# A change to a kernel

A Trainium2 kernel in raw Bass. Each change is traced through the code before it is run; then its result is given, and at the end why.

## The inputs

From the reference program:

~~~python
kernel_name = 'mk_metaformer_d1_conv_nchw512_r2_ff7dfa'
~~~

The reference program's inputs, by name, type and shape:

~~~text
x: float32 [4, 256, 32, 32]
L0_conv_gn_gamma: float32 [256]
L0_conv_gn_beta: float32 [256]
L0_conv_qkv_w: float32 [768, 256, 16]
L0_conv_qkv_b: float32 [768]
L0_conv_proj_w: float32 [256, 256, 5]
L0_conv_proj_b: float32 [256]
~~~

## The kernel

This version passes the check below. Parts that the changes do not touch are left out, as marked.

~~~python
from contextlib import ExitStack
import concourse.bass as bass
from concourse import mybir
F32 = mybir.dt.float32
F16 = mybir.dt.float16
I32 = mybir.dt.int32
ALU = mybir.AluOpType
ACT = mybir.ActivationFunctionType
X = mybir.AxisListType.X
ABSMAX = bass.bass_isa.ReduceOp.absmax
P = 128
NB, T, C = 4, 1024, 256
CT = C // P
HALF = T // 2
TAPS, PTAPS = 16, 5
PH_TAPS = TAPS // 2
# ... lines 17 to 19 left out
PAIRS, TILES = 2, 3
STEPS = PAIRS * NB
# ... lines 22 to 24 left out
SEQW = HALF + PH_TAPS
# ... lines 26 to 31 left out
def build(nc, x_tok, w_qkv, b_qkv, gamma, beta, w_proj, b_proj, ident_in, group_in, ramp_in, out_tok):
    with ExitStack() as ctx:
# ... lines 34 to 40 left out
        U = sb("U", [P, 2, CT, NB, 3, SEQW], F16)
# ... lines 42 to 48 left out
        eo = arena[:, 0:CT * 2 * SEQW].rearrange("p (c r w) -> p c r w", c=CT, r=2)
        diff = arena[:, CT * 2 * SEQW:2 * CT * 2 * SEQW].rearrange("p (d c w) -> p d c w", d=2, c=CT)
# ... lines 51 to 60 left out
        ln = sb("ln", [P, NB, 8, 2], F32)
        st = sb("st", [P, 8, 6], F32)
        gs = sb("gs", [P, CT, 4], F32)
        gn = sb("gn", [P, CT, 4], F32)
# ... lines 65 to 68 left out
        am = sb("am", [P, 8], F32)
# ... lines 70 to 81 left out
        PWN = PAIRS * PTAPS * C
        pws = Wf[:, 0:2 * PWN].bitcast(F32)
        pw = Wf[:, 2 * PWN:4 * PWN].rearrange("p (l a k o) -> p l a k o", l=2, a=PAIRS, k=PTAPS)
        WT = 2 * CT * 3 * PH_TAPS * P
        BUF = 2 * 2 * 8 * C
        pbb = Wf[:, 4 * PWN:4 * PWN + 2 * C].bitcast(F32)
        xf = Wf[:, WT:WT + BUF].bitcast(F32).rearrange("p (n i c) -> p n i c", n=2, i=8)
        base = Wf[:, 2 * WT - BUF // 2:2 * WT + BUF // 2].bitcast(F32).rearrange("p (n i c) -> p n i c", n=2, i=8)
        x1, ob = (Uf[:, q * BUF:(q + 1) * BUF].bitcast(F32).rearrange("p (n i c) -> p n i c", n=2, i=8) for q in range(2))
        small = Uf[:, 2 * BUF:2 * BUF + 2240].bitcast(F32)
        zz = small[:, 0:512].rearrange("p (i c) -> p i c", i=8)
# ... lines 93 to 97 left out
        alpha = sb("alpha", [P, STEPS], F32)
        nmr = sb("nmr", [P, NB, 8], F32)
        pwsc = sb("pwsc", [P, 2], F32)
# ... lines 101 to 103 left out
        psV = ps("psV", [P, HALF])
        names = """par_in pads x_in0 x_in1 z_done zv_done zT_done gstat_done gmm_done ab_done eo_done diff_done uhi_done
            ulo_done ln_sq ln_var gn_var gn_sq ws_in0 ws_in1 wam_done war_done wsc_done wsum_done whi_done wlo_done
# ... lines 107 to 113 stand in the diff
            def __init__(self, eng, name, run, per_run, start=None):
                self.eng, self.sem, self.per_run, self.n = eng, S[name], per_run, 0
                self.start = run * per_run if start is None else start
            def done(self, ins):
                ins.then_inc(self.sem, 1)
                self.n += 1
            def wait(self):
                self.eng.wait_ge(self.sem, self.start + self.n)
            def step(self, ins):
                self.done(ins)
                self.wait()
            def end(self):
                assert self.n == self.per_run, (self.sem, self.n, self.per_run)
        def pow2(ch, src, k, scale, inverse):
# ... lines 128 to 130 left out
            ch.done(v.tensor_scalar(scale.bitcast(I32), bits[:, 0:1], -1.0, (254 + k) * EXP23, ALU.mult, ALU.add))
            ch.step(v.tensor_scalar(inverse.bitcast(I32), bits[:, 0:1], 1.0, -k * EXP23, ALU.mult, ALU.add))
        def rstd(ch, eng, var, eps, out, sq_asked, sq_done, runs):
# ... lines 134 to 137 left out
            v.tensor_scalar(n, var, eps, None, ALU.add).then_inc(S[sq_asked], 1)
# ... lines 139 to 142 left out
            ch.step(v.tensor_scalar(s, s, -0.5, 1.5, ALU.mult, ALU.add))
            ch.step(v.tensor_tensor(out, q, s, ALU.mult))
        WSTAGES = ("wmax0", "wmax1", "wscale", "wsum0", "wsum1", "wsum2", "wsum3", "w00", "w01", "w10", "w11")
        def tile_weights(m, slots):
            return [(slot, (kind, m)) for slot, kind in zip(slots, WSTAGES)]
        def table(*lists):
            t = {}
            for slot, entry in sorted(sum(lists, []), key=lambda e: e[0]):
                t.setdefault(slot, []).append(entry)
            return t
# ... lines 153 to 175 stand in the diff
            for i in range(8):
# ... lines 177 to 188 stand in the diff
        def wait(eng, name, value):
            if not (is_int(value) and value <= 0):
                eng.wait_ge(S[name], value)
        def pa(n, p):
            return p - 1 if is_int(n) and n % NB == 0 else p
        def ba(n, b):
            return (n - 1) % NB if is_int(n) else b - 1
        block = ctx.enter_context(nc.Block())
        @block.sync
        def _(sp):
# ... lines 199 to 222 left out
            sp.wait_ge(S["conv_done"], 9 * STEPS - 6)
            sp.dma_start(pws, w_proj).then_inc(S["pws_in"], 16)
            sp.dma_start(pbb, b_proj.to_broadcast([P, C])).then_inc(S["pw_in"], 16)
            sp.wait_ge(S["conv_done"], 9 * STEPS - 3)
            for b in range(NB):
                if b >= 2:
                    sp.wait_ge(S["base_done"], b - 1)
                sp.dma_start(xf[:, b % 2, :, :].rearrange("p (j r) c -> p j (r c)", r=2), xv[b]) \
                    .then_inc(S[f"xf_in{b % 2}"], 16)
            for run, (b, i, n) in enumerate(RUNS):
                sp.wait_ge(S["o_done"], run + 1)
                sp.dma_start(ov[b][:, i // 2:(i + n) // 2], ob[:, b % 2, i:i + n, :].rearrange("p (j r) c -> p j (r c)", r=2)) \
                    .then_inc(S[f"out_sent{b % 2}"], 16)
            sp.wait_ge(S["out_sent0"], 16 * 2)
            sp.wait_ge(S["out_sent1"], 16 * 3)
# ... lines 238 to 244 stand in the diff
                if kind.startswith("wsum"):
                    for h in range(int(kind[4]) * SUMS // 4, (int(kind[4]) + 1) * SUMS // 4):
                        c, t = h // (SUMS // CT), h % (SUMS // CT) * SUM_TAPS
                        wait(pool, "wlo_done", PARTS * k + h - 1 if h >= 2 else PARTS * (k - 1) + SUMS)
                        pool.wait_ge(S[f"ws_in{c}"], 16 * (k + 1))
                        g.tensor_tensor(wsum[:, h % 2], wst[:, c, 0, t:t + SUM_TAPS], wst[:, c, 1, t:t + SUM_TAPS],
                                        ALU.add).then_inc(S["wsum_done"], 1)
# ... lines 252 to 257 stand in the diff
                            .then_inc(S["diff_done"], 1)
                    def low(q):
                        if q:
                            pool.wait_ge(S["diff_done"], 2 * k + q)
                            pool.wait_ge(S["ulo_done"], 3 * k + q)
                        pool.wait_ge(S["eo_done"], 4 * k + 2)
                        pool.wait_ge(S["uhi_done"], 3 * k + q + 1)
                        g.tensor_tensor(U[:, 1, :, k, q, 0:SEQW - 1], seq[q], U[:, 0, :, k, q, 0:SEQW - 1],
                                        ALU.subtract).then_inc(S["ulo_done"], 1)
                    if k:
                        low(0)
                    difference(0)
                    difference(1)
                    low(1)
                    low(2)
                if kind == "pads":
                    pool.wait_ge(S["wlo_done"], 6 * PARTS)
                    for p in range(PAIRS):
# ... lines 276 to 285 stand in the diff
                    pool.wait_ge(S["c_z"], k + 1)
                    g.tensor_tensor(base[:, k % 2], base[:, k % 2], pbb[:, :].rearrange("p (o c) -> p o c", o=1)
                                    .to_broadcast([P, 8, C]), ALU.add).then_inc(S["base_done"], 1)
            def amax(run):
                pool.wait_ge(S["yam_done"], run + 1)
                g.tensor_tensor(am[:, 6:7], am[:, 2:3], ramp[:, 1, 1:2], ALU.mult)
                pool.drain()
                g.partition_all_reduce(amr[:, 2:3], am[:, 6:7], P, ABSMAX).then_inc(S["yar_done"], 1)
            pool.wait_ge(S["bam_done"], 1)
            g.partition_all_reduce(amr[:, 1:2], am[:, 1:2], P, ABSMAX).then_inc(S["bar_done"], 1)
            g.memset(eo[:, :, :, 0:LEFT], 0.0).then_inc(S["pads"], 1)
            g.memset(eo[:, :, :, LEFT + HALF:SEQW], 0.0).then_inc(S["pads"], 1)
            for kind in START["gpsimd"]:
# ... lines 299 to 306 stand in the diff
                        amax(3 * n)
                    if i == 12:
                        amax(3 * n + 1)
            step(0, False, 0)
            with pool.Fori(1, NB - 1) as n:
                step(n, True)
            step(NB - 1, True, NB - 1)
            step(NB, True, NB)
            with pool.Fori(NB + 1, STEPS - 1) as n:
                step(n, True)
# ... lines 317 to 335 stand in the diff
                          bias=ab[:, c, 1:2], scale=ab[:, c, 0:1]).then_inc(S["eo_done"], 1)
                if kind == "ln":
                    sqrt("ln_var", "ln_sq", k + 1, 8)
                    act.wait_ge(S["z_nm"], k + 1)
                    for i in range(ZA if k == 0 else 8):
                        a(xs[:, k % 2, i, :], xs[:, k % 2, i, :], ACT.Identity, bias=nmr[:, k, i:i + 1],
                          scale=ln[:, k, i, 1:2]).then_inc(S["z_done"], 1)
                if kind == "gn":
                    sqrt("gn_var", "gn_sq", k + 1, CT)
                    act.wait_ge(S["ab_done"], k + 1)
                    act.wait_ge(S["pads"], 2)
                    wait(act, "ulo_done", 3 * k)
                    wait(act, "diff_done", 2 * k)
                    phase(0)
                    act.wait_ge(S["eo_done"], 4 * k + 2)
                    a(U[:, 0, :, k, 0, 0:SEQW - 1], eo[:, :, 0, 1:SEQW], ACT.Copy).then_inc(S["uhi_done"], 1)
                if kind == "phase":
                    phase(1)
                if kind == "split":
                    for d in range(2):
# ... lines 356 to 361 stand in the diff
                        act.wait_ge(S["conv_done"], 27 + 3 * j + 1 + ("ws", "w0", "w1").index(kind[:2]))
                scale = wsc[:, 0, k:k + 1]
                if kind.startswith("wsum"):
                    for h in range(int(kind[4]) * SUMS // 4, (int(kind[4]) + 1) * SUMS // 4):
                        act.wait_ge(S["wsum_done"], SUMS * k + h + 1)
                        c, t = h // (SUMS // CT), h % (SUMS // CT) * SUM_TAPS
                        a(W[:, j, 0, c, 0, t:t + SUM_TAPS], wsum[:, h % 2], ACT.Copy, scale=scale) \
                            .then_inc(S["whi_done"], 1)
                if kind in ("w00", "w01", "w10", "w11"):
                    q, c = int(kind[1]), int(kind[2])
                    a(W[:, j, 0, c, 1 + q], wst[:, c, q], ACT.Copy, scale=scale).then_inc(S["whi_done"], 1)
            def qk_hi(run, hd, part):
# ... lines 374 to 408 stand in the diff
                        vt = psT[:, :].rearrange("p (s h c) -> p s h c", s=8, h=2)
                        a(vT[:, :, 0, 0:D], vt[:, :, 0, :], ACT.Copy, scale=vscale[:, 0:1]).then_inc(S["vh_done"], 1)
                        a(vT[:, :, 1, D:P], vt[:, :, 1, :], ACT.Copy, scale=vscale[:, 0:1]).then_inc(S["vh_done"], 1)
                    if attn and 1 <= i <= UNITS:
# ... lines 413 to 416 left out
                        a(probT[:, 0, :, u % 4 * P:(u % 4 + 1) * P], psT[:, :].rearrange("p (s t) -> p s t", s=8),
                          ACT.Copy).then_inc(S["ph_done"], 1)
                    if attn and i < UNITS:
# ... lines 420 to 423 left out
                        a(prob, psS[:, :], ACT.Exp, bias=smx[:, 1:2], scale=esc[:, hd, 0:1],
                          accum_out=smx[:, 2:3]).then_inc(S["e_done"], 1)
                    if conv and i in (2, 8, 14):
                        j = i // 6
                        act.wait_ge(S["conv_done"], 9 * n + 3 * j + 1)
                        wait(act, "y1_done", 3 * n + j)
                        a(m_sb[:, :], bank[0][:, :], ACT.Identity, bias=qb[:, 3 * p + j:3 * p + j + 1],
                          scale=isc[:, 3 * p + j:3 * p + j + 1]).then_inc(S["m_done"], 1)
# ... lines 432 to 434 left out
                    if attn and i in (5, 9, 13, 17):
# ... lines 436 to 439 left out
                        a(hbuf[R:R + D, 0, :], psV[O:O + D, :], ACT.Copy, scale=2.0 ** -PROB_BITS) \
                            .then_inc(S["ht_done"], 1)
                        act.wait_ge(S["hs_done"], 4 * k + gi + 1)
                        a(H[pa(n, p)][R:R + D, 0, ba(n, b), r, 1:1 + HALF], hbuf[R:R + D, 1, :], ACT.Copy) \
                            .then_inc(S["hh_done"], 1)
# ... lines 445 to 452 stand in the diff
            with act.Fori(1, NB - 1) as n:
                step(n, 0, n, True, True)
            step(NB - 1, 0, NB - 1, True, True, NB - 1)
            step(NB, 1, 0, True, True, NB)
            with act.Fori(NB + 1, STEPS - 1) as n:
                step(n, 1, n - NB, True, True)
            step(STEPS - 1, 1, NB - 1, True, True, STEPS - 1)
            step(STEPS, 2, 0, True, False)
        @block.tensor
        def _(pe):
            mm, tr = nc.tensor.matmul, nc.tensor.transpose
            batch_reg = pe.alloc_register("batch")
            def fresh(b):
                if is_int(b):
# ... lines 467 to 469 left out
            def z_transpose(b):
                wait(pe, "eo_done", 4 * b)
# ... lines 472 to 485 left out
            def project(b, i, p):
                q, (j, r) = 8 * b + i, (i // 2, i % 2)
# ... lines 488 to 494 stand in the diff
                elif q < 3:
                    pe.wait_ge(S[("m_done", "y0_done", "y1_done")[q]], 3 * STEPS)
                else:
                    pe.wait_ge(S["pj_used"], q - 2)
                for t in range(PTAPS):
                    d = r + t - 2
                    col = 1 + d // 2 + j * P
                    for hl, wl in ((0, 0), (0, 1), (1, 0)):
                        last = mm(bank[q % 3][:, p * C:(p + 1) * C], H[p][:, hl, b, d % 2, col:col + P],
                                  pw[:, wl, p, t, :], start=(t == 0 and hl + wl == 0),
                                  stop=(t == PTAPS - 1 and hl == 1), skip_group_check=True)
                if p == PAIRS - 1:
                    last.then_inc(S["pj_done"], 1)
# ... lines 508 to 514 stand in the diff
                            group_mean(e)
                    if attn and i in (5, 9, 13, 17):
                        gi = (i - 5) // 4
# ... lines 518 to 526 left out
                                          stop=(s + l == 8))
                        last.then_inc(S["pv_done"], 1)
                    if attn and 1 <= i <= UNITS:
# ... lines 530 to 535 stand in the diff
                        for s in range(8):
                            last = tr(psT[:, s * P:(s + 1) * P], prob[:, s * P:(s + 1) * P], ident[:, :])
                        last.then_inc(S["t_done"], 1)
# ... lines 539 to 549 left out
                    if conv:
                        q = i // 2
                        j, kind = q // 3, q % 3
# ... lines 553 to 560 stand in the diff
                        bb = fresh(b)
                        for t in range(PH_TAPS):
                            for wl, ul in ((0, 0), (0, 1), (1, 0)):
# ... lines 564 to 568 left out
                    if not conv:
                        for kind, e, *tile in LATE.get(i, []):
                            if kind == "tile":
                                project(e, *tile)
                if conv:
# ... lines 574 to 576 left out
                    else:
                        pe.wait_ge(S["eo_done"], 4 * NB)
# ... lines 579 to 594 left out
        def _(dve):
            v = nc.vector
            def layer_norm_stats(ch, src, dst):
                for i in range(8):
                    ch.done(v.bn_stats(st[:, i, :], src[:, i, :]))
                ch.wait()
                for i in range(8):
                    ch.done(v.bn_aggr(dst[:, i, :], st[:, i, :]))
                ch.wait()
            def layer_norm(b):
# ... lines 605 to 611 left out
                if b == 0:
                    dve.wait_ge(S["z_nm"], 1)
                    for i in range(ZA, 8):
                        v.tensor_scalar(xs[:, 0, i, :], xs[:, 0, i, :], ln[:, 0, i, 1:2], nmr[:, 0, i:i + 1], ALU.mult,
                                        ALU.add).then_inc(S["zv_done"], 1)
            group_chains = [Chain(dve, "c_g", b, 19) for b in range(NB)]
            def group_stats(b):
# ... lines 619 to 623 left out
                ch.wait()
                for c in range(CT):
                    ch.done(v.bn_aggr(gs[:, c, 0:2], st[:, 2 * c:2 * c + 2, :].rearrange("p a b -> p (a b)")))
                ch.wait()
                ch.step(v.tensor_tensor(gs[:, :, 2], gs[:, :, 0], gs[:, :, 0], ALU.mult))
                v.tensor_tensor(gs[:, :, 1], gs[:, :, 1], gs[:, :, 2], ALU.add).then_inc(S["gstat_done"], 1)
            def group_norm(b):
                ch = group_chains[b]
                dve.wait_ge(S["gmm_done"], b + 1)
                ch.step(v.tensor_copy(gn[:, :, 0:2].rearrange("p c k -> p k c"),
                                      psV[:, 0:2 * CT].rearrange("p (k c) -> p k c", k=2)))
                ch.step(v.tensor_tensor(gn[:, :, 2], gn[:, :, 0], gn[:, :, 0], ALU.mult))
                ch.step(v.tensor_tensor(gn[:, :, 3], gn[:, :, 1], gn[:, :, 2], ALU.subtract))
                rstd(ch, dve, gn[:, :, 3], 1e-5, gn[:, :, 1], "gn_var", "gn_sq", b + 1)
                ch.step(v.tensor_tensor(gn[:, :, 1], gn[:, :, 1], par[:, 0, :], ALU.mult))
                ch.step(v.tensor_tensor(gn[:, :, 2], gn[:, :, 0], gn[:, :, 1], ALU.mult))
                ch.step(v.tensor_tensor(gn[:, :, 2], par[:, 1, :], gn[:, :, 2], ALU.subtract))
                wait(dve, "eo_done", 4 * b)
                ch.done(v.tensor_scalar(ab[:, :, 0], gn[:, :, 1], usc[:, 0:1], None, ALU.mult))
                v.tensor_scalar(ab[:, :, 1], gn[:, :, 2], usc[:, 0:1], None, ALU.mult).then_inc(S["ab_done"], 1)
                ch.end()
            def weights(kind, m):
                j = m % 3
                if kind in ("wmax0", "wmax1"):
                    c = int(kind[4])
                    dve.wait_ge(S[f"ws_in{c}"], 16 * (m + 1))
                    v.tensor_reduce(am[:, 4 + c:5 + c], wst[:, c].rearrange("p s k o -> p (s k o)"), X, ALU.max,
                                    apply_absolute_value=True).then_inc(S["c_m"], 1)
                if kind == "wscale":
                    ch = Chain(dve, "c_w", m, 4)
                    dve.wait_ge(S["c_m"], 2 * (m + 1))
                    v.tensor_tensor(am[:, 0:1], am[:, 4:5], am[:, 5:6], ALU.max).then_inc(S["wam_done"], 1)
                    dve.wait_ge(S["war_done"], m + 1)
                    pow2(ch, amr[:, 0:1], WK, wsc[:, 0, m:m + 1], wsc[:, 1, m:m + 1])
                    v.tensor_tensor(isc[:, m:m + 1], wsc[:, 1, m:m + 1], usc[:, 1:2], ALU.mult) \
                        .then_inc(S["wsc_done"], 1)
                    ch.end()
                if kind.startswith("wsum"):
                    for h in range(int(kind[4]) * SUMS // 4, (int(kind[4]) + 1) * SUMS // 4):
                        c, t = h // (SUMS // CT), h % (SUMS // CT) * SUM_TAPS
                        dve.wait_ge(S["whi_done"], PARTS * m + h + 1)
                        v.scalar_tensor_tensor(W[:, j, 1, c, 0, t:t + SUM_TAPS], wsum[:, h % 2],
                                               wsc[:, 0, m:m + 1], W[:, j, 0, c, 0, t:t + SUM_TAPS],
                                               ALU.mult, ALU.subtract).then_inc(S["wlo_done"], 1)
                if kind in ("w00", "w01", "w10", "w11"):
                    q, c = int(kind[1]), int(kind[2])
# ... lines 670 to 676 stand in the diff
                    group_stats(k)
                if kind == "gn":
                    group_norm(k)
                if kind == "low":
# ... lines 681 to 688 stand in the diff
                dve.wait_ge(S["yar_done"], run + 1)
                if j == 0:
# ... lines 691 to 698 left out
            def finish_y(n, p, j):
# ... lines 700 to 702 left out
                v.scalar_tensor_tensor(y[:, HALF:T], bank[2][:, :], isc[:, 3 * p + j:3 * p + j + 1], m_sb[:, :], ALU.mult,
                                       ALU.add).then_inc(S["y1_done"], 1)
                dve.wait_ge(S["y1_done"], 3 * n + j + 1)
                dve.wait_ge(S["y0_done"], 3 * n + j + 1)
                v.tensor_reduce(am[:, 2:3], y[:, :], X, ALU.max, apply_absolute_value=True).then_inc(S["yam_done"], 1)
            def qk_lo(run, hd, runs):
                ch = Chain(dve, "c_k", runs, 3)
                dve.wait_ge(S["qk_hi"], 2 * runs + 2)
                ch.done(v.scalar_tensor_tensor(stack[D:P, hd, 0, :], yqk[0:D, :], ysc[0:D, 0:1], stack[0:D, hd, 0, :],
                                               ALU.mult, ALU.subtract))
                ch.step(v.scalar_tensor_tensor(stack[D:P, hd, 2, :], yqk[D:P, :], ysc[D:P, 0:1], stack[D:P, hd, 1, :],
                                               ALU.mult, ALU.subtract))
# ... lines 715 to 717 left out
            def tile_stats(b, i):
                dve.wait_ge(S["pj_used"], 8 * b + i + 1)
                v.bn_stats(xst[:, b % 2, i, :], x1[:, b % 2, i, :]).then_inc(S["bn_done"], 1)
            def project(b, i):
                q = 8 * b + i
                ch = Chain(dve, "c_x", q, 1)
                if i == 0:
                    dve.wait_ge(S["base_done"], b + 1)
                    wait(dve, "ob_done", 8 * (b - 1))
                dve.wait_ge(S["pj_done"], q + 1)
                x = x1[:, b % 2, i, :]
                ch.step(v.scalar_tensor_tensor(x, bank[q % 3][:, 0:C], alpha[:, b:b + 1], base[:, b % 2, i, :],
                                               ALU.mult, ALU.add))
                v.scalar_tensor_tensor(x, bank[q % 3][:, C:2 * C], alpha[:, NB + b:NB + b + 1], x, ALU.mult, ALU.add) \
                    .then_inc(S["pj_used"], 1)
                ch.end()
# ... lines 734 to 742 stand in the diff
                score, found = tail[:, 0:3, 0:count], tail[:, 3:6, 0:count]
                mark, shl, shr, a1, a2 = (tail[:, 6 + q, 0:count] for q in range(5))
                whole = [taili[:, q, 0:count] for q in range(7)]
                hots = hot[:, 0:count, :]
# ... lines 747 to 762 stand in the diff
                    dve.wait_ge(S["bn_done"], 8 * b + i0 + count)
                    for i in range(i0, i0 + count):
                        ch.done(v.bn_aggr(ln[:, b, i, :], xst[:, b % 2, i, :]))
                    ch.wait()
                if kind == "norm":
# ... lines 768 to 779 stand in the diff
                        ch.step(v.tensor_reduce(tail[:, w, 0:count], hots, X, ALU.max))
                    ch.step(v.tensor_scalar(found, score, -1.0, 16.0, ALU.mult, ALU.add))
                    ch.step(v.scalar_tensor_tensor(found, score, 0.5, found, ALU.is_gt, ALU.mult))
                if kind == "shift":
                    value, by, left, right, both, low_digit, high_digit = whole
                    for q, c in ((mark, 0), (shl, 39), (shr, 40)):
                        ch.done(v.tensor_scalar(q, zz[:, 0:count, c], 0.5, None, ALU.is_gt))
                    ch.done(v.scalar_tensor_tensor(value, found[:, 1, :], 16.0, found[:, 0, :], ALU.mult, ALU.add))
                    ch.step(v.tensor_copy(by, found[:, 2, :]))
                    ch.done(v.tensor_tensor(a1, mark, shl, ALU.mult))
                    ch.done(v.tensor_tensor(left, value, by, ALU.logical_shift_left))
                    ch.step(v.tensor_tensor(right, value, by, ALU.logical_shift_right))
                    ch.done(v.tensor_tensor(mark, mark, a1, ALU.subtract))
                    ch.step(v.tensor_scalar(left, left, 255, None, ALU.bitwise_and))
                    ch.done(v.tensor_tensor(shl, left, a1, ALU.mult))
                    ch.step(v.tensor_tensor(a2, mark, shr, ALU.mult))
                    ch.step(v.tensor_tensor(shr, right, a2, ALU.mult))
                    ch.done(v.tensor_tensor(both, shl, shr, ALU.add))
# ... lines 798 to 800 left out
                if kind == "mark":
                    digit = tail[:, 11:13, 0:count]
                    for q in range(2):
                        ch.done(v.scalar_tensor_tensor(digit[:, q, :], whole[5 + q], 1.0, a1, ALU.add, ALU.mult))
                    ch.wait()
                    ch.step(v.tensor_scalar(digit, digit, -1.0, None, ALU.add))
                    dve.wait_ge(S["ob_done"], 8 * b + i0 + count)
                    for q, off in enumerate((64, 72)):
                        ch.step(v.tensor_tensor(hots, ramp[:, 1:2, :].to_broadcast([P, count, 16]),
                                                digit[:, q, :].rearrange("p (i o) -> p i o", o=1)
                                                .to_broadcast([P, count, 16]), ALU.is_equal))
                        w = ob[:, b % 2, tiles, off:off + 16]
                        last = v.scalar_tensor_tensor(w, hots, 2.0, w, ALU.mult, ALU.add)
                        if q == 0:
                            ch.step(last)
                        else:
                            last.then_inc(S["o_done"], 1)
                    ch.end()
# ... lines 819 to 826 stand in the diff
                        dve.wait_ge(S["s_done"], 16 * k + u + 1)
                        ch.step(v.reduce_max(smx[:, 0:1], psS[:, :], X))
                        v.tensor_scalar(smx[:, 1:2], smx[:, 0:1], esc[:, hd, 1:2], None, ALU.mult) \
                            .then_inc(S["nb_done"], 1)
                    if attn and i == 0:
                        vt = psT[:, :].rearrange("p (s h c) -> p s h c", s=8, h=2)
                        dve.wait_ge(S["vh_done"], 2 * k + 2)
                        for hd in range(2):
                            v.scalar_tensor_tensor(vT[:, :, hd, D * (1 - hd):D * (2 - hd)], vt[:, :, hd, :], vscale[:, 0:1],
                                                   vT[:, :, hd, D * hd:D * (hd + 1)], ALU.mult, ALU.subtract) \
                                .then_inc(S["vl_done"], 1)
                    if attn and 1 <= i <= UNITS:
                        u = i - 1
                        dve.wait_ge(S["ph_done"], 16 * k + u + 1)
                        v.tensor_tensor(probT[:, 1, :, u % 4 * P:(u % 4 + 1) * P],
                                        psT[:, :].rearrange("p (s t) -> p s t", s=8),
                                        probT[:, 0, :, u % 4 * P:(u % 4 + 1) * P], ALU.subtract) \
# ... lines 844 to 856 left out
                    if conv and i in (4, 10, 16):
# ... lines 858 to 860 left out
                        if j == 0:
                            wait(dve, "vt_done", n)
                        else:
                            wait(dve, "qk_hi", 4 * n + 2 * (j - 1))
                        y = yv if j == 0 else yqk
                        v.scalar_tensor_tensor(y[:, 0:HALF], bank[1][:, :], isc[:, 3 * p + j:3 * p + j + 1], m_sb[:, :],
                                               ALU.mult, ALU.add).then_inc(S["y0_done"], 1)
# ... lines 868 to 873 left out
                    if attn and i in (5, 9, 13, 17):
# ... lines 875 to 879 left out
                        v.scalar_tensor_tensor(hbuf[R:R + D, 1, :], psV[R:R + D, :], 2.0 ** -PROB_BITS,
                                               hbuf[R:R + D, 0, :], ALU.mult, ALU.add).then_inc(S["hs_done"], 1)
                        dve.wait_ge(S["hh_done"], 4 * k + gi + 1)
                        v.tensor_tensor(Hb[R:R + D, 1, ba(n, b), r, 1:1 + HALF], hbuf[R:R + D, 1, :],
# ... lines 884 to 892 stand in the diff
            ch = Chain(dve, "c_b", 0, 6)
            ch.done(v.tensor_reduce(am[:, 4:5], par[:, 0, :], X, ALU.max, apply_absolute_value=True))
            ch.step(v.tensor_reduce(am[:, 5:6], par[:, 1, :], X, ALU.max, apply_absolute_value=True))
            v.tensor_scalar(am[:, 1:2], am[:, 4:5], (8.0 * T) ** 0.5, am[:, 5:6], ALU.mult, ALU.add) \
# ... lines 897 to 900 left out
            for kind in START["vector"][1:]:
                extra(kind, 0)
            step(0, 0, 0, False, True, 0)
            with dve.Fori(1, NB - 1) as n:
                step(n, 0, n, True, True)
            step(NB - 1, 0, NB - 1, True, True, NB - 1)
            step(NB, 1, 0, True, True, NB)
            with dve.Fori(NB + 1, STEPS - 1) as n:
                step(n, 1, n - NB, True, True)
            step(STEPS - 1, 1, NB - 1, True, True, STEPS - 1)
# ... lines 911 to 940 left out
        args.append(nc.dram_tensor(name, a.shape, mybir.dt.from_np(a.dtype), kind="ExternalInput").ap())
# ... lines 942 to 946 left out
~~~

## The check

Each version is built for the chip and then run in the instruction-level simulator with its race detector on. The run must end, and the outputs must be finite and agree with the reference within bounds. A version can fail by a data race, a semaphore race, a deadlock, NaN or inf, wrong values, a read of memory that it has not written, or a refusal by the build. The simulator fills memory that was never written with NaN and refuses most reads of bytes that still belong to an earlier tile. The race detector takes semaphore waits and drains, with what follows from them, as order. Queue order serves between TensorE's matmuls and transposes, except in the row-tile case below; on another engine it does not order a compute instruction's write after an earlier compute instruction's read, whatever the distance. It also counts as data races, when nothing orders them, two engines on one PSUM bank and 32-partition quadrant, reads included; two matmuls from different row tiles of one tiling mode into one bank and quadrant; and two Pool instructions in which different Q7 cores both read or both write the same 16 partitions, the cores being counted from each operand's start partition. A wait on an engine's compute instruction covers its earlier compute instructions. Most reads of SBUF or PSUM bytes last written under another tensor's name are refused, padding included.

## Change 1, to the kernel above

~~~diff
--- before.py
+++ after.py
@@ -107,7 +107,7 @@
             bam_done bar_done conv_done m_done y0_done y1_done yam_done yar_done ysc_done
             s_done nb_done e_done pn_done t_done ph_done pl_done pv_done ht_done hs_done hh_done hl_done z_nm bn_done pws_in
             vt_done vh_done vl_done qk_hi qk_done pw_in pwam_done pwar_done pwsc_done pwhi_done pw_done
-            xf_in0 xf_in1 xf_used zf_done base_done pj_done pj_used f_var f_sq f_nm ob_done o_done out_sent0 out_sent1
+            xf_in0 xf_in1 xf_used zf_done base_done pj_done pj_used f_var f_sq f_nm zz_done ob_done o_done out_sent0 out_sent1
             c_a c_b c_g c_m c_w c_u c_y c_s c_k c_x c_f c_p c_z""".split()
         S = {n: sem(n) for n in names}
         class Chain:
@@ -153,23 +153,26 @@
         def batch_input(b, *slots):
             return [(slot, (kind, b)) for slot, kind in zip(slots, ("ln", "zT", "gstat", "gmm", "gn", "phase", "split"))]
         EXTRA = {
-            0: table(batch_input(1, 0, 4, 4, 7, 7, 7, 7), tile_weights(1, (1, 1, 1, 2, 2, 2, 2, 2, 2, 2, 2)),
-                     batch_input(2, 7, 10, 10, 12, 12, 12, 12), tile_weights(2, (8, 8, 8, 9, 9, 9, 9, 9, 9, 9, 9)),
-                     batch_input(3, 12, 14, 14, 16, 16, 16, 16)),
-            3: table(tile_weights(3, (1, 3, 4, 5, 5, 5, 5, 6, 7, 8, 8)), tile_weights(4, (9, 10, 11, 11, 11, 12, 12, 15, 16, 16, 17))),
-            4: table(tile_weights(5, (2, 3, 4, 4, 4, 5, 5, 6, 7, 8, 9)), [(10, ("pads", 0))]),
-            STEPS - 1: {8: [("pwmax", 0)], 11: [("pw", 0)], 15: [("base", 0)]},
+            0: table(batch_input(1, 0, 4, 4, 7, 7, 7, 10), tile_weights(1, (1, 1, 1, 2, 2, 2, 2, 2, 2, 2, 2)),
+                     batch_input(2, 6, 10, 10, 12, 12, 12, 14), tile_weights(2, (8, 8, 8, 9, 9, 9, 9, 9, 9, 9, 9)),
+                     batch_input(3, 11, 15, 15, 16, 16, 16, 17)),
+            3: table(tile_weights(3, (1, 4, 5, 6, 6, 7, 7, 8, 9, 10, 10)), tile_weights(4, (12, 14, 14, 16, 16, 17, 17))),
+            4: table(list(zip((1, 3, 3, 4), [(kind, 4) for kind in WSTAGES[7:]])),
+                     tile_weights(5, (6, 7, 7, 8, 8, 9, 10, 11, 12, 12, 14)), [(15, ("pads", 0))]),
+            STEPS - 1: {8: [("pwmax", 0)], 10: [("pwscale", 0)], 11: [("pw", 0)], 12: [("pw", 1)],
+                        **{15 + q // 2: [("base", 0, 4 * (q // 2)), ("base", 0, 4 * (q // 2) + 2)] for q in (0, 2)}},
         }
-        START = {"vector": ("ln", "wmax0", "wmax1", "gstat", "wscale", "gn", "wsum0", "low", "wsum1", "wsum2", "wsum3",
-                            "w00", "w01", "w10", "w11"),
+        START = {"vector": ("ln", "wmax0", "wmax1", "gstat", "wscale", "gn", "wsum0", "low", "wsum1", "split", "wsum2",
+                            "wsum3", "w00", "w01", "w10", "w11"),
                  "scalar": ("ln", "wsum0", "gn", "wsum1", "phase", "wsum2", "wsum3", "w00", "w01", "split", "w10", "w11"),
                  "gpsimd": ("wscale", "wsum0", "wsum1", "wsum2", "wsum3", "split")}
         RUNS = ((0, 0, 8), (1, 0, 8), (2, 0, 8), (3, 0, 4), (3, 4, 4))
         LATE = {}
         def late(slot, kind, b, *more):
             LATE.setdefault(slot, []).append((kind, b) + more)
-        for b, slot in ((1, 1), (2, 8), (3, 14)):
-            late(slot, "base", b)
+        for b, slots in ((1, (1, 2, 3, 3)), (2, (7, 8, 9, 9)), (3, (13, 13, 14, 15))):
+            for q, slot in enumerate(slots):
+                late(slot, "base", b, 2 * q)
         LEFT_OVER = 3
         BESIDE = 3 * 16 - LEFT_OVER
         for b in range(NB):
@@ -177,12 +180,15 @@
                 for p in range(PAIRS):
                     h = 16 * b + 2 * i + p
                     late(h * (UNITS + 1) // BESIDE if h < BESIDE else SLOTS - 1 if b < 3 else SLOTS + i, "tile", b, i, p)
-        late_slots = {"stats": (7, 13, 19, 22, 25), "norm": (8, 14, 19, 22, 25), "ob": (8, 14, 19, 22, 25),
-                      "zz": (9, 15, 20, 22, 25), "find": (9, 15, 20, 23, 25), "shift": (10, 16, 21, 24, 25),
-                      "mark": (11, 17, 21, 24, 25)}
-        for run in range(len(RUNS)):
-            for kind, slots in late_slots.items():
-                late(slots[run], kind, run)
+        late_slots = {"stats": (6, 14, 19, 22, 25), "norm": (6, 14, 19, 22, 25), "zz": (7, 15, 19, 22, 25),
+                      "find": (8, 18, 20, 23, 25), "shift": (11, 18, 20, 24, 25), "mark": (12, 19, 21, 24, 25)}
+        ob_slots = ((7, 8, 9, 10), (15, 16, 16, 17), (19, 19, 19, 19), (22, 22), (25, 25))
+        for run, (_, i0, _) in enumerate(RUNS):
+            for kind in ("stats", "norm", "zz", "find", "shift"):
+                late(late_slots[kind][run], kind, run)
+            for q, slot in enumerate(ob_slots[run]):
+                late(slot, "ob", run, i0 + 2 * q)
+            late(late_slots["mark"][run], "mark", run)
         LAST = max(LATE) + 1
         def is_int(v):
             return isinstance(v, int)
@@ -238,7 +244,7 @@
         @block.gpsimd
         def _(pool):
             g = nc.gpsimd
-            def extra(kind, k):
+            def extra(kind, k, tile=None):
                 if kind == "wscale":
                     pool.wait_ge(S["wam_done"], k + 1)
                     g.partition_all_reduce(amr[:, 0:1], am[:, 0:1], P, ABSMAX).then_inc(S["war_done"], 1)
@@ -252,6 +258,8 @@
                 if kind == "split":
                     seq = (eo[:, :, 0, 1:SEQW], diff[:, 0, :, 0:SEQW - 1], diff[:, 1, :, 0:SEQW - 1])
                     def difference(d):
+                        if k in (0, NB - 1):
+                            return
                         pool.wait_ge(S["eo_done"], 4 * (k + 1))
                         wait(pool, "ulo_done", 3 * k)
                         g.tensor_tensor(seq[1 + d], eo[:, :, 1, d:d + SEQW - 1], seq[0], ALU.subtract) \
@@ -276,10 +284,10 @@
                         for e in (0, HW - 1):
                             g.memset(H[p][:, :, :, :, e:e + 1].rearrange("p a b r w -> p (a b r) w"), 0.0) \
                                 .then_inc(S["pads"], 1)
-                if kind == "pw":
+                if kind == "pwscale":
                     pool.wait_ge(S["pwam_done"], 1)
                     g.partition_all_reduce(amr[:, 3:4], am[:, 3:4], P, ABSMAX).then_inc(S["pwar_done"], 1)
-                if kind == "base":
+                if kind == "base" and tile == 6:
                     pool.wait_ge(S["pw_in"], 16)
                     pool.wait_ge(S["zf_done"], 8 * (k + 1))
                     g.tensor_tensor(base[:, k % 2], base[:, k % 2], xf[:, k % 2], ALU.add).then_inc(S["c_z"], 1)
@@ -299,8 +307,8 @@
                 extra(kind, 0)
             def step(n, attn, more=None):
                 for i in range(SLOTS):
-                    for kind, k in EXTRA.get(more, {}).get(i, []):
-                        extra(kind, k)
+                    for entry in EXTRA.get(more, {}).get(i, []):
+                        extra(*entry)
                     if attn and i == 0:
                         amax(3 * n - 1)
                     if i == 6:
@@ -317,19 +325,26 @@
             step(STEPS - 1, True, STEPS - 1)
             amax(3 * STEPS - 1)
             for i in range(LAST):
-                for kind, b, *_ in LATE.get(i, []):
+                for kind, b, *tile in LATE.get(i, []):
                     if kind == "base":
-                        extra(kind, b)
+                        extra(kind, b, *tile)
+                    if kind == "zz":
+                        pool.wait_ge(S["f_nm"], b + 1)
+                        wait(pool, "o_done", b)
+                        run, (b, i0, count) = b, RUNS[b]
+                        for t in range(count):
+                            g.tensor_scalar(zz[:, t, :], x1[:, b % 2, i0 + t, 0:64], ln[:, b, i0 + t, 1:2],
+                                            nmr[:, b, i0 + t:i0 + t + 1], ALU.mult, ALU.add).then_inc(S["zz_done"], 1)
         @block.scalar
         def _(act):
             a = nc.scalar.activation
             def sqrt(asked, done, runs, width):
                 act.wait_ge(S[asked], runs)
                 a(nt[:, 1, 0:width], nt[:, 0, 0:width], ACT.Sqrt).then_inc(S[done], 1)
-            def extra(kind, k):
+            def extra(kind, k, tile=None):
                 j = k % 3
                 if kind in ("pw", "base"):
-                    last_stage(kind, k)
+                    last_stage(kind, k, tile)
                 def phase(r):
                     for c, src in ((0, psS), (1, psT)):
                         a(eo[:, c, r, LEFT:LEFT + HALF], src[:, r * HALF:(r + 1) * HALF], ACT.Identity,
@@ -356,6 +371,8 @@
                         act.wait_ge(S["diff_done"], 2 * k + d + 1)
                         a(U[:, 0, :, k, 1 + d, 0:SEQW - 1], diff[:, d, :, 0:SEQW - 1], ACT.Copy) \
                             .then_inc(S["uhi_done"], 1)
+                    if k == NB - 1:
+                        act.wait_ge(S["ulo_done"], 3 * k + 1)
                 if kind.startswith("wsum") or kind in ("w00", "w01", "w10", "w11"):
                     act.wait_ge(S["wsc_done"], k + 1)
                     if k >= 3:
@@ -374,35 +391,36 @@
                 act.wait_ge(S["ysc_done"], run + 1)
                 R = part * D
                 a(stack[R:R + D, hd, part, :], yqk[R:R + D, :], ACT.Copy, scale=ysc[R:R + D, 0:1]).then_inc(S["qk_hi"], 1)
-            def last_stage(kind, b):
+            def last_stage(kind, b, tile=None):
                 if kind == "pw":
                     act.wait_ge(S["pwsc_done"], 1)
-                    a(pw[:, 0].rearrange("p a k o -> p (a k o)"), pws, ACT.Copy, scale=pwsc[:, 0:1]) \
-                        .then_inc(S["pwhi_done"], 1)
+                    a(pw[:, 0, b].rearrange("p k o -> p (k o)"), pws[:, b * PWN // 2:(b + 1) * PWN // 2], ACT.Copy,
+                      scale=pwsc[:, 0:1]).then_inc(S["pwhi_done"], 1)
                 if kind == "base":
-                    act.wait_ge(S[f"xf_in{b % 2}"], 16 * (b // 2 + 1))
-                    if b == 1:
+                    if tile == 0:
+                        act.wait_ge(S[f"xf_in{b % 2}"], 16 * (b // 2 + 1))
+                    if tile == 0 and b == 1:
                         act.wait_ge(S["conv_done"], 9 * STEPS)
-                    if b >= 2:
+                    if tile == 0 and b >= 2:
                         act.wait_ge(S["pj_used"], 8 * (b - 1))
-                    for i in range(8):
+                    for i in (tile, tile + 1):
                         a(base[:, b % 2, i, :], xf[:, b % 2, i, :], ACT.Identity, bias=nmr[:, b, i:i + 1],
                           scale=ln[:, b, i, 1:2]).then_inc(S["zf_done"], 1)
                 if kind == "norm":
                     sqrt("f_var", "f_sq", b + 1, RUNS[b][2])
                 if kind == "ob":
                     act.wait_ge(S["f_nm"], b + 1)
-                    b, i0, count = RUNS[b]
+                    b = RUNS[b][0]
                     if b >= 2:
                         act.wait_ge(S[f"out_sent{b % 2}"], 16)
-                    for i in range(i0, i0 + count):
+                    for i in (tile, tile + 1):
                         a(ob[:, b % 2, i, :], x1[:, b % 2, i, :], ACT.Identity, bias=nmr[:, b, i:i + 1],
                           scale=ln[:, b, i, 0:1]).then_inc(S["ob_done"], 1)
             def step(n, p, b, attn, conv, more=None):
                 k = n - 1
                 for i in range(SLOTS if conv else LAST):
-                    for kind, e in EXTRA.get(more, {}).get(i, []):
-                        extra(kind, e)
+                    for entry in EXTRA.get(more, {}).get(i, []):
+                        extra(*entry)
                     if attn and i == 0:
                         act.wait_ge(S["vt_done"], k + 1)
                         act.wait_ge(S["ysc_done"], 3 * k + 1)
@@ -445,8 +463,8 @@
                     if conv and i in (13, 14):
                         qk_hi(3 * n + 1, 0, i - 13)
                     if not conv:
-                        for kind, e, *_ in LATE.get(i, []):
-                            last_stage(kind, e)
+                        for entry in LATE.get(i, []):
+                            last_stage(*entry[:3])
             for kind in START["scalar"]:
                 extra(kind, 0)
             step(0, 0, 0, False, True, 0)
@@ -488,7 +506,7 @@
                 if i == 0 and p == 0:
                     pe.wait_ge(S["hl_done"], 4 * (NB + b + 1))
                 if q == 0 and p == 0:
-                    pe.wait_ge(S["pw_done"], 1)
+                    pe.wait_ge(S["pw_done"], PAIRS)
                     pe.wait_ge(S["pads"], 6)
                 if p:
                     pass
@@ -508,7 +526,7 @@
             def step(n, p, b, attn, conv, more=None):
                 k = n - 1
                 for i in range(SLOTS if conv else LAST):
-                    for kind, e in EXTRA.get(more, {}).get(i, []):
+                    for kind, e, *_ in EXTRA.get(more, {}).get(i, []):
                         if kind == "zT":
                             z_transpose(e)
                         if kind == "gmm":
@@ -530,6 +548,7 @@
                         u = i - 1
                         pe.wait_ge(S["pn_done"], 16 * k + u + 1)
                         if u == 0:
+                            pe.wait_ge(S["ulo_done"], 3 * NB)
                             pe.wait_ge(S["vl_done"], 2 * k + 2)
                         else:
                             pe.wait_ge(S["pl_done"], 16 * k + u)
@@ -553,8 +572,10 @@
                         if i % 2 == 0:
                             wait(pe, ("m_done", "y0_done", "y1_done")[kind], 3 * n + j)
                             pe.wait_ge(S["wlo_done"], PARTS * (3 * p + j) + SUMS + 2 * kind - (SUMS // 2 if more == 0 and i == 0 else 0))
-                            if i == 0 or more == 0 and i <= 4:
-                                pe.wait_ge(S["ulo_done"], kind + 1 if more == 0 else 3 * NB)
+                            if more == 0 and i <= 4:
+                                pe.wait_ge(S["ulo_done"], kind + 1)
+                            elif i == 0 and is_int(p) and p == 0:
+                                pe.wait_ge(S["ulo_done"], 3 * n + 3)
                         if more == 0 and i == 1:
                             pe.wait_ge(S["wlo_done"], SUMS)
                         c = i % 2
@@ -670,7 +691,13 @@
                     dve.wait_ge(S["whi_done"], PARTS * m + SUMS + 2 * q + c + 1)
                     v.scalar_tensor_tensor(W[:, j, 1, c, 1 + q], wst[:, c, q], wsc[:, 0, m:m + 1],
                                            W[:, j, 0, c, 1 + q], ALU.mult, ALU.subtract).then_inc(S["wlo_done"], 1)
-            def extra(kind, k):
+            def extra(kind, k, tile=None):
+                if kind == "split" and k in (0, NB - 1):
+                    dve.wait_ge(S["eo_done"], 4 * (k + 1))
+                    wait(dve, "ulo_done", 3 * k)
+                    for d in range(2):
+                        v.tensor_tensor(diff[:, d, :, 0:SEQW - 1], eo[:, :, 1, d:d + SEQW - 1], eo[:, :, 0, 1:SEQW],
+                                        ALU.subtract).then_inc(S["diff_done"], 1)
                 if kind == "ln":
                     layer_norm(k)
                 if kind == "gstat":
@@ -681,8 +708,10 @@
                     dve.wait_ge(S["uhi_done"], 1)
                     v.tensor_tensor(U[:, 1, :, 0, 0, 0:SEQW - 1], eo[:, :, 0, 1:SEQW], U[:, 0, :, 0, 0, 0:SEQW - 1],
                                     ALU.subtract).then_inc(S["ulo_done"], 1)
-                if kind in ("pwmax", "pw"):
+                if kind in ("pwmax", "pwscale"):
                     last_stage(kind, k)
+                if kind == "pw":
+                    proj_low(k)
                 weights(kind, k)
             def scale_y(run, j, n):
                 ch = Chain(dve, ("c_u", "c_y")[j > 0], n if j == 0 else 2 * n + j - 1, 4 if j == 0 else 5)
@@ -734,9 +763,14 @@
                 if q:
                     tile_stats((q - 1) // 8, (q - 1) % 8)
             def run_results(run):
-                return 37 + 2 * RUNS[run][2]
+                return 37 + RUNS[run][2]
             chains = [Chain(dve, "c_f", None, run_results(run), sum(run_results(q) for q in range(run)))
                       for run in range(len(RUNS))]
+            def proj_low(p):
+                dve.wait_ge(S["pwhi_done"], p + 1)
+                v.scalar_tensor_tensor(pw[:, 1, p].rearrange("p k o -> p (k o)"), pws[:, p * PWN // 2:(p + 1) * PWN // 2],
+                                       pwsc[:, 0:1], pw[:, 0, p].rearrange("p k o -> p (k o)"), ALU.mult, ALU.subtract) \
+                    .then_inc(S["pw_done"], 1)
             def last_stage(kind, run):
                 ch, (b, i0, count) = chains[run], RUNS[run]
                 tiles, stats = slice(i0, i0 + count), ln[:, b, i0:i0 + count]
@@ -747,16 +781,12 @@
                 if kind == "pwmax":
                     dve.wait_ge(S["pws_in"], 16)
                     v.tensor_reduce(am[:, 3:4], pws, X, ALU.max, apply_absolute_value=True).then_inc(S["pwam_done"], 1)
-                if kind == "pw":
+                if kind == "pwscale":
                     cp = Chain(dve, "c_p", 0, 4)
                     dve.wait_ge(S["pwar_done"], 1)
                     pow2(cp, amr[:, 3:4], PK, pwsc[:, 0:1], pwsc[:, 1:2])
                     v.tensor_scalar(alpha[:, :], vsc[:, :], pwsc[:, 1:2], None, ALU.mult).then_inc(S["pwsc_done"], 1)
                     cp.end()
-                    dve.wait_ge(S["pwhi_done"], 1)
-                    v.scalar_tensor_tensor(pw[:, 1].rearrange("p a k o -> p (a k o)"), pws, pwsc[:, 0:1],
-                                           pw[:, 0].rearrange("p a k o -> p (a k o)"), ALU.mult, ALU.subtract) \
-                        .then_inc(S["pw_done"], 1)
                 if kind == "stats":
                     if run == len(RUNS) - 1:
                         tile_stats(b, 7)
@@ -768,12 +798,8 @@
                     rstd(ch, dve, stats[:, :, 1], 1e-5, stats[:, :, 1], "f_var", "f_sq", run + 1)
                     ch.step(v.scalar_tensor_tensor(nmr[:, b, tiles], stats[:, :, 0], -1.0, stats[:, :, 1], ALU.mult, ALU.mult))
                     v.tensor_scalar(stats[:, :, 0], stats[:, :, 1], 1.0, None, ALU.add).then_inc(S["f_nm"], 1)
-                if kind == "zz":
-                    for i in range(count):
-                        ch.done(v.tensor_scalar(zz[:, i, :], x1[:, b % 2, i0 + i, 0:64], ln[:, b, i0 + i, 1:2],
-                                                nmr[:, b, i0 + i:i0 + i + 1], ALU.mult, ALU.add))
-                    ch.wait()
                 if kind == "find":
+                    dve.wait_ge(S["zz_done"], 8 * b + i0 + count)
                     for w, off in enumerate((32, 40, 48)):
                         ch.step(v.scalar_tensor_tensor(hots, zz[:, 0:count, off:off + 16], 0.5,
                                                        ramp[:, 0:1, :].to_broadcast([P, count, 16]), ALU.is_gt, ALU.mult))
@@ -819,8 +845,8 @@
             def step(n, p, b, attn, conv, more=None):
                 k = n - 1
                 for i in range(SLOTS if conv else LAST):
-                    for kind, e in EXTRA.get(more, {}).get(i, []):
-                        extra(kind, e)
+                    for entry in EXTRA.get(more, {}).get(i, []):
+                        extra(*entry)
                     if attn and i < UNITS:
                         u, hd = i, i // 8
                         ch = Chain(dve, "c_s", 16 * k + u, 2)
@@ -884,9 +910,9 @@
                                         Hb[R:R + D, 0, ba(n, b), r, 1:1 + HALF], ALU.subtract).then_inc(S["hl_done"], 1)
                     if not conv:
                         for kind, e, *tile in LATE.get(i, []):
-                            if kind != "tile":
+                            if kind not in ("tile", "base", "ob", "zz"):
                                 last_stage(kind, e)
-                            elif tile[1] == PAIRS - 1:
+                            elif kind == "tile" and tile[1] == PAIRS - 1:
                                 project(e, tile[0])
             extra("ln", 0)
             dve.wait_ge(S["par_in"], 96)
~~~

### Trace

1. The hunks in order.
- Names: adds semaphore `zz_done`.
- Tables: moves slots in `EXTRA`, `START` and `LATE`; splits "base" into two-tile pieces, "pw" into `pwscale` and two `pw`, "ob" into pairs; "zz" keeps one entry per run.
- Pool: `difference` returns for k 0 and 3; `pwscale` does the all-reduce; "base" acts on tile 6 only; "zz" is now written here (`zz`, `x1`, `ln`, `nmr`, `zz_done`).
- Scalar: `pw` per pair, `base` and `ob` per two tiles, extra `ulo_done` wait for k 3.
- Tensor: `pw_done` waited to 2; the `ulo_done` waits change.
- Vector: `diff` for k 0 and 3, `proj_low`, chain count 37+count, `find` waits on `zz_done`.

2. `diff_done`, now incremented by two engines. Vector does k=0 (values 1, 2). Pool does k=1 after `wait(pool, "ulo_done", 3)`, and `low(2)` waits on `diff_done` 2 before making ulo 3. Vector does k=3 after ulo 9, and pool's k=2 differences precede that. Is overwriting `diff` safe? `low(1)` and `low(2)` of the previous batch wait on uhi and themselves read `diff`, and ulo 3k follows them. The increments are ordered, and this closes.

3. PE `ulo_done`. Step 0 waits kind+1 = 1, 2, 3 at i = 0, 2, 4. Step 1 at i=0 waits 6, enough for batch 1; step 3 waits 12. For p=1 the wait of 12 was already made at u=0 of step 1. Batch 3's split stands at slot 17 of step 0, ahead of step 1 on Pool, Scalar and Vector, so no cycle arises. Whether attention buffers in `arena` are reused against the late `ulo` reads depends on left-out lines; no verdict is drawn from it.

4. Weight tables. m=3 takes eleven slots 1..10 in step 3; m=4 takes seven stages there (12..17) and `WSTAGES[7:]`, which is w00..w11, at 1, 3, 3, 4 in step 4. For m=4, j=1, act waits conv_done 31 and more, which PE makes in step 3 from i=6 on, before slot 14. m=5 runs 6..14, and "pads" at 15 waits on wlo 6*PARTS, whose last increment is at slot 14. Closed.

5. Projection weights. PWN = 2*5*256 = 2560, so each pair has 1280 elements; `pws[:, b * PWN // 2:(b + 1) * PWN // 2]` gives 0:1280 and 1280:2560, and `pw[:, 0, b]` is 5*256 = 1280. Vector `pwscale` waits on `pwar_done` from Pool at the same slot; act makes pwhi 1 and 2, `proj_low` waits p+1, PE waits `PAIRS`. Closed.

6. "base" pieces. The EXTRA comprehension gives 15: tiles 0, 2 and 16: tiles 4, 6. Act makes 8 zf increments per batch, and Pool at tile 6 waits 8(k+1). For b=2, act waits pj_used 8; tiles h≤15 fall at slot 15*17//45 = 5, ahead of slot 7. For b=3 it waits pj_used 16 at slot 13: h=31 falls at 527//45 = 11. Closed.

7. Chain counts. Removing `count` zz results turns 37+2*count into 37+count: 45 and 41. `ch.end()` agrees. `zz_done` targets are 8, 16, 24, 28, 32; Pool makes 8+8+8+4+4. Closed.

8. Slot order of stats. SLOTS must be 18: a branch at i=17 exists, and the last tile at SLOTS+7 must be no later than stats at 25. Run 0 stats at 6 needs bn_stats of tile 7, made in `project(1,0)`: h=17, 289//45 = 6, with tiles appended to LATE before stats. Closed.

9. `zz` overwrite. Pool waits `o_done` ≥ run, which follows vector's find, shift and mark of the earlier run. Run 2 at slot 19 needs mark 1 (19), run 3 at 22 needs mark 2 (21), run 4 at 25 needs mark 3 (24): no cycle. The first write to `zz`, which lies over U, follows f_nm 1, after all convolutions. Closed.

10. `x1` overwrite. Pool now reads `x1[:, b % 2, i0 + t, 0:64]`. What keeps vector's `project(b+2, 0)` from overwriting it? Formerly vector made the read itself and passed `ch.wait()` before going on. `project` now waits on
`dve.wait_ge(S["base_done"], b + 1)`, `wait(dve, "ob_done", 8 * (b - 1))`, and `pj_done`.
None is `zz_done`; only `find` waits on that.
For batch 2: h=33 gives 561//45 = 12, while find of run 0 is at slot 8 and waited zz_done 8. Vector has passed it, so this is ordered.

11. For batch 3: `"tile"` with b=3 goes to SLOTS+i, so `project(3, 0)` is at slot 18. Find of run 1 is also at slot 18 (`"find": (8, 18, ...)`). Tiles are appended before the run loop, so within LATE[18] vector does `project(3, 0)` first and `dve.wait_ge(S["zz_done"], 16)` second. Its write is `x1[:, 1, 0, :]`, and Pool's run 1, t=0 reads `x1[:, 1, 0, 0:64]`.

12. Does another wait cover it?
- base_done 4 comes from Pool's "base" 3, tile 6, at slot 15. In LATE[15] bases are appended first, so Pool issues it before zz of run 1 at slot 15; a wait on it covers only Pool's earlier instructions.
- ob_done 16 comes from act, which for run 1 waits on f_nm 2 alone; b=1 has no out_sent wait. Act waits for nothing of Pool's zz.
- pj_done 25 comes from PE, whose waits here are on hl_done and pj_used.
- Vector's zz_done waits before slot 18: only find 0, value 8.
- zz of run 1 starts after f_nm 2, made by vector at slot 14. That orders its start, not its end.
So the Pool read and the Vector write of x1[:, 1, 0, 0:64] are unordered. The Trainium skill's architecture overview says engines run in parallel and synchronise only through semaphores, so position in the slot table gives no order.

13. The remaining x1 reuse. `project(3, 1)` is at slot 19, after find 1's wait, and is safe. Runs 2 to 4 have no later overwriting projection. `ln` and `nmr` columns of a batch are not rewritten after f_nm, except by the disjoint tiles of runs 3 and 4. The per-pair ob keeps its 8-per-batch counts.

14. Weighing: the deadlock, count and shape checks close. The unordered read and overwrite of x1 tile 0 of batch 1 is missing on every schedule as far as semaphore order goes, whatever the actual timing. The forecast is that the race detector reports Pool's zz read against Vector's projection write.

Verdict before the run: it fails with a data race (chance of passing: 5 in 100).

### Result

The version failed with a data race.

~~~text
RaceCondition: Single-core race (core 0)
WRITE(U) without proper synchronization with prior op READ(U) which is Pool instruction #199, but this WRITE is only synchronized with Pool instructions through #198.
Prior Instruction I-460 :  PL TensorScalarPtr wait:S[o_done]>=1 out=[dt.float32@U_set+8192:[[12480, 128], [1, 64]]] in=[dt.float32@U_set+2048:[[12480, 128], [1, 64]], dt.float32@ln_set+17:[[64, 128], [1, 1]], dt.float32@nmr_set+8:[[32, 128], [1, 1]]] op0=AluOpType.mult reverse0=False op1=AluOpType.add reverse1=False apply_transpose=False is_tensor_scalar_addr=False is_scalar_tensor_tensor=False is_tensor_tensor_scan=False negate_second_output=False  update:S[zz_done]++1
Current Instruction I-15347 : DVE TensorScalarPtr wait:S[pj_done]>=25 out=[dt.float32@U_set+2048:[[12480, 128], [1, 256]]] in=[dt.float32@cM_set:[[512, 128], [1, 256]], dt.float32@alpha_set+3:[[8, 128], [1, 1]], dt.float32@W_set+12288:[[18432, 128], [1, 256]]] op0=AluOpType.mult reverse0=False op1=AluOpType.add reverse1=False apply_transpose=False is_tensor_scalar_addr=False is_scalar_tensor_tensor=True is_tensor_tensor_scan=False negate_second_output=False  update:S[c_x]++1
~~~

## Trying a fix

Steps 11 and 12 found this fault. Pool I-460 is run 1's first zz read: U_set+2048, ln_set+17 and nmr_set+8 all give batch 1, tile 0. DVE I-15347, with alpha_set+3 and pj_done 25, is project(3, 0) overwriting that tile.

~~~diff
--- before.py
+++ after.py
@@ -754,4 +754,5 @@
                     dve.wait_ge(S["base_done"], b + 1)
                     wait(dve, "ob_done", 8 * (b - 1))
+                    wait(dve, "zz_done", 8 * (b - 1))
                 dve.wait_ge(S["pj_done"], q + 1)
                 x = x1[:, b % 2, i, :]
~~~

Batches 2 and 3 now wait for zz_done 8 and 16, so every Pool read of the reused x1 half precedes its overwrite; batches 0 and 1 wait for nothing. Pool's zz of run 1 needs only f_nm 2, o_done 1 and its base of batch 3, all from work ahead of project(3, 0), so no cycle forms. No chain count changes. A race later than the reported one could still have been hidden, in runs 2 to 4 or in left-out lines. Chance of passing: 88 in 100.

The patched version passed the check.

The pass confirms that the `zz_done` wait closes the reported pair and that it brings no deadlock or second fault; the patched version was not run on a chip. It cures the fault and keeps the change. `project(3, 0)` now waits for all eight reads of run 1, though it overwrites only tile 0, and gives up that overlap. Moving run 1's `find` to slot 17 should also do, untested.

## Why change 1 failed

The rule is that a write over bytes which another engine reads must be ordered after the end of that read, by its own wait, by an earlier wait on the writing engine or by a chain of waits. The skill's architecture overview says that engines run in parallel and only semaphores order them. Before the change, Vector made the reads itself and `ch.wait()` closed them.

A chip is exposed to the same hazard: a late Pool would take batch 3 values for batch 1. Whether the timing ever allows it was not tried.

The trace in hindsight. The forecast was right. Steps 10 to 12 decided it, and they hold. The recounts hold: 561//45 = 12, 527//45 = 11, chain counts 45 and 41, `zz_done` targets 8, 16, 24, 28, 32. Step 3 left the `arena` reuse to unprinted lines, and step 8 inferred SLOTS = 18 from the slots used. The patched version keeps the `diff_done`, `ulo_done`, `pw` and two-tile `base` code as it stands here, and its pass shows no fault there under the check.

To carry over. When a read moves to another engine, list every later overwrite of the bytes it reads and check that each is ordered after the new reader's read, by its own wait, by an earlier wait on the writing engine or through a chain of waits. Here Vector's wait on an earlier Pool instruction (`base_done`), and its `zz_done` wait placed after the overwrite in the same slot, did not cover it, while for batch 2 the earlier `find` had already waited on `zz_done` 8.
